# A change to a kernel

A Trainium2 kernel in raw Bass. Each change is traced through the code before it is run; then its result is given, and at the end why.

## The inputs

From the reference program:

~~~python
kernel_name = 'mk_gnn_preln_d4_gnn_r8_20fe96'
~~~

The reference program's inputs, by name, type and shape:

~~~text
x: float32 [6250, 128]
src: int32 [106250]
dst: int32 [106250]
L0_gnn_mlp_w1: float32 [256, 64]
L0_gnn_mlp_b1: float32 [64]
L0_gnn_mlp_w2: float32 [64, 1]
L0_gnn_mlp_b2: float32 [1]
L0_gnn_conv_w: float32 [128, 128]
L0_gnn_conv_b: float32 [128]
L1_gnn_W1: float32 [128, 256]
L1_gnn_b1: float32 [256]
L1_gnn_W2: float32 [256, 128]
L1_gnn_b2: float32 [128]
L2_gnn_Wm1: float32 [128, 256]
L2_gnn_bm1: float32 [256]
L2_gnn_Wm2: float32 [256, 128]
L2_gnn_bm2: float32 [128]
L2_gnn_Wn1: float32 [256, 256]
L2_gnn_bn1: float32 [256]
L2_gnn_Wn2: float32 [256, 128]
L2_gnn_bn2: float32 [128]
L3_gnn_W0: float32 [128, 128]
L3_gnn_b0: float32 [128]
L3_gnn_W1: float32 [128, 128]
L3_gnn_b1: float32 [128]
L3_gnn_W2: float32 [128, 128]
L3_gnn_b2: float32 [128]
~~~

## The kernel

This version passes the check below. Parts that the changes do not touch are left out, as marked.

~~~python
import concourse.bass as bass
from concourse import mybir
from contextlib import ExitStack
P = 128
N = 6250
E = 106250
D = 128
MH = 64
HID = 256
EPS = 1e-5
WIN_SHIFT = 7
NW = -(-N // P)
# ... lines 13 to 16 left out
STEPS = T + NW - 1
S = 4
# ... lines 19 to 22 left out
KEYS = 3
NORMS = 4
GROUPS = -(-STEPS // S)
KPAD = TPAD
# ... lines 27 to 33 left out
assert KPAD >= GROUPS * S and 1 << WIN_SHIFT == P
# ... lines 35 to 40 left out
RUN = 1024
RUN_TILES = RUN // P
RUNS = -(-E // RUN)
SLOTS = RUNS - 1
RA = RUNS // S
COLS = RUNS * RUN_TILES
SCATTERS = COLS // S
DUMP = (1 << SRC_BITS) - 1
HALVES = ((0, 25), (25, DB))
HALF_C = 25
AR = 5
LAYERS = 6
EARLY = [[], [], []]
UNITS = []
for n, (w0, w1) in enumerate(SETS):
    UNITS += [(0, SPARE + n, 0, DB, "spare")] + [(0, w, 0, DB, "whole") for w in range(w0, w1)]
    UNITS += [(1, w, c0, c1, "early") for b0, b1, c0, c1 in EARLY[n] for w in range(b0, b1)]
LATE_C = {w: max((c1 for one in EARLY for b0, b1, c0, c1 in one if b0 <= w < b1), default=0) for w in range(DB)}
for q in range(1, LAYERS):
    UNITS += [(q, SPARE, 0, DB, "spare")]
    UNITS += [(q, w, LATE_C[w], DB, "late") if q == 1 and LATE_C[w] else (q, w, 0, DB, "whole") for w in range(DB)]
FIRST = {q: UNITS.index((q, SPARE, 0, DB, "spare")) for q in range(LAYERS)}
# ... lines 63 to 68 stand in the diff
    if value > 0:
        eng.wait_ge(sem, value)
def pipeline(count, stages):
    for at in range(count + max(lag for lag, _ in stages)):
        for lag, stage in stages:
            if 0 <= at - lag < count:
                stage(at - lag)
def build(nc, a, out):
    f32, i32, bf16, f16 = mybir.dt.float32, mybir.dt.int32, mybir.dt.bfloat16, mybir.dt.float16
    ALU, ACT, AX = mybir.AluOpType, mybir.ActivationFunctionType, mybir.AxisListType
    ENG = mybir.EngineType
    table = nc.dram_tensor("table", (NW * P, MH + D), f32, kind="Internal").ap()
    h_rows = nc.dram_tensor("h_rows", (GROUPS, P, S * D), f32, kind="Internal").ap()
    low_list = nc.dram_tensor("low_list", (KPAD, P), bf16, kind="Internal").ap()
    edge_list = [nc.dram_tensor(n, (TPAD, P), i32, kind="Internal").ap() for n in ("src_list", "dst_list")]
    key_list = nc.dram_tensor("key_list", (KPAD, P), f32, kind="Internal").ap()
    adj = nc.dram_tensor("adj", (BLOCKS * P << ROW_BITS, 1), f16, kind="Internal").ap()
    adj_rows = adj.rearrange("(w p r) o -> w p (r o)", p=P, r=1 << ROW_BITS)
    with ExitStack() as ctx, ExitStack() as early:
        def sb(name, shape, dt=f32, at=ctx):
            return at.enter_context(nc.sbuf_tensor(name, shape, dt))
        def sem(name):
            return ctx.enter_context(nc.semaphore(name))
# ... lines 92 to 128 left out
        key_row = room[:, 0:KEYS * RUN].rearrange("p (r t e) -> p r t e", r=KEYS, t=RUN_TILES)
        assert KEYS * RUN <= DB * P // 2
# ... lines 131 to 134 left out
        w_down = {n: sb("w_" + n, [P, 2, D]) for n in ("L1_gnn_W2", "L2_gnn_Wm2", "L2_gnn_Wn2")}
        b_row = {n: sb("b_" + n, [P, D]) for n in ("L0_gnn_conv_b", "L1_gnn_b2", "L2_gnn_bm2", "L2_gnn_bn2",
                                                   "L3_gnn_b0", "L3_gnn_b1", "L3_gnn_b2")}
        b_col = {n: sb("b_" + n, [P, 2]) for n in ("L1_gnn_b1", "L2_gnn_bm1", "L2_gnn_bn1")}
        b_mlp1 = sb("b_mlp1", [P, MH])
        w_mlp2 = sb("w_mlp2", [P, MH])
        b_mlp2 = sb("b_mlp2", [P, 1])
        half_b2 = sb("half_b2", [P, 1])
        src_of = sb("src_of", [P, KPAD], i32, early)
        local_dst = sb("local_dst", [P, KPAD], f32, early)
        window_of = sb("window_of", [P, KPAD], i32, early)
        weight = sb("weight", [P, KPAD], f32, early)
        tile_of = sb("tile_of", [P, TC], i32, early)
        dst_mlp = sb("dst_mlp", [P, NB, PARTS, MH], bf16, early)
        key = sb("key", [P, KPAD], f32, early)
        chunk_of = sb("chunk_of", [P, KPAD], f32, early)
# ... lines 151 to 165 stand in the diff
        in_sets = sb("in_sets", [P, EARLIER, TC], f32, early)
        in_sets_p = sb("in_sets_p", [P, EARLIER], f32, early)
        last_window_i = sb("last_window_i", [P, TC], i32, early)
        last_window = sb("last_window", [P, TC], f32, early)
        last_step = sb("last_step", [P, TC], f32, early)
        tile_iota = sb("tile_iota", [P, TC], f32, early)
        new_weight = sb("new_weight", [P, 2, S], f32, early)
        rest = sb("rest", [P, 2, S], f32, early)
        weight_parts = sb("weight_parts", [P, 2, S, PARTS + 1], bf16, early)
        logit = sb("logit", [P, 2, S], f32, early)
        tanh_half = sb("tanh_half", [P, 2, S], f32, early)
        h = sb("h", [P, NB, D], f32, early)
        with ExitStack() as first:
            step_iota = sb("step_iota", [P, KPAD], f32, first)
            window_f = sb("window_f", [P, KPAD], f32, first)
            under_rows = sb("under_rows", [P, RING * S * (MH + D) - 2 * KPAD], f32, first)
            lists = sb("lists", [P, 2, TC, P], i32, first)
            carried = sb("carried", [P, SLOTS * RUN_TILES], f32, first)
            spare_row = sb("spare_row", [P, SLOTS, RUN_TILES], f32, first)
# ... lines 185 to 205 left out
        early.close()
# ... lines 207 to 219 left out
        zero16 = slot_of[:, :, :].rearrange("p w j -> p (w j)").bitcast(f16)
        rows_i = lists[:, :, :, :]
        spot = acc.ap().rearrange("p b d -> p (b d)")
        REACHED = TC * KPAD // 2
        reached = spot[:, 0:REACHED].bitcast(bf16).rearrange("p (c k) -> p c k", c=TC)
        rows_f = spot[:, 0:2 * TC * P].rearrange("p (e c j) -> p e c j", e=2, c=TC)
        rows_s = rows_f.bitcast(i32)
        low_i = spot[:, 2 * TC * P:3 * TC * P].bitcast(i32).rearrange("p (c j) -> p c j", c=TC)
        low_b = spot[:, 3 * TC * P:3 * TC * P + TC * P // 2].bitcast(bf16).rearrange("p (c j) -> p c j", c=TC)
        rows_n = rows_f
        src_i, dst_i = (rows_n[:, e, :, :].rearrange("p c j -> p (c j)").bitcast(i32) for e in range(2))
        src_mlp = spot[:, REACHED:REACHED + NW * MH].rearrange("p (b m) -> p b m", b=NW)
        assert 3 * TC * P + TC * P // 2 <= REACHED and REACHED + NW * MH <= NB * D
        ps = ctx.enter_context(nc.psum_tensor("ps", [P, 4096], f32))
        BANK = 512
# ... lines 235 to 241 stand in the diff
            "p r h (s t c) -> p r h s t c", s=S // 2, t=PARTS)
        ps_node_t = ps[:, 0:2 * BANK].rearrange("p (r n) -> p r n", r=2)
        ps_node = ps[:, 2 * BANK:4 * BANK].rearrange("p (r b d) -> p r b d", r=2, b=MB)
        ps_tile_halves = ps[:, 4 * BANK:6 * BANK].rearrange("p (h k) -> p h k", h=2)[:, :, 0:KPAD // 2]
        ps_tile_t = ps[:, 6 * BANK:6 * BANK + TC]
        ps_needed = ps[:, 7 * BANK:7 * BANK + EARLIER]
        ps_edges = ps[:, 4 * BANK:4 * BANK + 2 * TC * P].rearrange("p (e k) -> p e k", e=2)
        ps_changes = ps[:, 4 * BANK:6 * BANK].rearrange("p (h k) -> p h k", h=2)[:, :, 0:KPAD // 2]
        ps_runs = ps_changes
        ps_keys = ps[:, 4 * BANK:4 * BANK + KPAD]
        ps_carry_b = ps[:, 6 * BANK:6 * BANK + SLOTS]
        ps_carry_p = ps[:, 7 * BANK:7 * BANK + 1]
        ps_sum = [ps[:, k * BANK:k * BANK + PARTS * D] for k in range(3)]
        ps_turn = ps[:, 3 * BANK:3 * BANK + 2 * D].rearrange("p (n d) -> p n d", n=2)
        ps_up = ps[:, 4 * BANK:4 * BANK + 2 * D].rearrange("p (h d) -> p h d", h=2)
        ps_down = ps[:, 5 * BANK:5 * BANK + D]
# ... lines 258 to 263 left out
        LAYER = [GCN1, MESSAGE, UPDATE, GCN3A, GCN3B, GCN3C]
# ... lines 265 to 267 left out
        iotas = sem("iotas")
        prep = sem("prep")
# ... lines 270 to 314 left out
        in_sets_set = sem("in_sets_set")
        combined = sem("combined")
        spared = sem("spared")
        needed_counted = sem("needed_counted")
        needed_set = sem("needed_set")
        rows_n_set = sem("rows_n_set")
        nat_turned = sem("nat_turned")
        nat_set = sem("nat_set")
        nat_changes = sem("nat_changes")
        changed_set = sem("changed_set")
        runs_counted = sem("runs_counted")
        keys_set = sem("keys_set")
        keys_turned = sem("keys_turned")
        key_rows_set = sem("key_rows_set")
        keys_stored = sem("keys_stored")
        key_row_in = [sem(f"key_row_in{j}") for j in range(KEYS)]
# ... lines 331 to 336 stand in the diff
        gathered = [sem(f"gathered{j}") for j in range(RING)]
        onehots = sem("onehots")
        rows_kept = [sem(f"rows_kept{j}") for j in range(RING)]
        rows_back = [sem(f"rows_back{j}") for j in range(RING)]
        low_in = [sem(f"low_in{j}") for j in range(LOW)]
        low_turned = sem("low_turned")
        spread = sem("spread")
        picking = sem("picking")
        picked = sem("picked")
        measured = sem("measured")
        degrees_set = sem("degrees_set")
        summed = sem("summed")
        added = sem("added")
        e_turned = sem("e_turned")
        e_turned_sb = sem("e_turned_sb")
        e_dst = sem("e_dst")
# ... lines 353 to 373 left out
        d_root = sem("d_root")
        d_own = sem("d_own")
        out_set = sem("out_set")
        out_stored = sem("out_stored")
        NODE_LOADS = 5
        LOADS = len(w_conv) + len(w_up) + len(w_down) + 1 + len(b_row) + 2 * len(b_col)
        STEPS_READ = 8
        CLEARING = 20
        block = ctx.enter_context(nc.Block())
        def node_blocks(i):
            return i * MB, min((i + 1) * MB, NW)
        def rows_gathered(eng, g):
            eng.wait_ge(gathered[g % RING], 16 * S * (g // RING + 1))
        def counted(g):
            return range(COLS * g // GROUPS, COLS * (g + 1) // GROUPS)
        def runs_begun(g):
# ... lines 390 to 395 stand in the diff
        def windows(g, engine):
            at = window_of[READ_FROM:READ_FROM + 1, bass.ds(g * S, S)]
            return nc.values_load_multi_w_load_instructions(
                at, engines=[engine], min_val=0, max_val=NW - 1,
                skip_runtime_bounds_check_because="a step's window is at most the last one, as the merge path has it")[1]
        def pieces_of(c0, c1, kind):
            if kind in ("spare", "whole"):
                return HALVES
            return ((c0, c1),) if c1 - c0 <= HALF_C else ((c0, (c0 + c1) // 2), ((c0 + c1) // 2, c1))
        PIECES = [(u, c0, c1) for u, (q, w, u0, u1, kind) in enumerate(UNITS) if kind != "spare" or q == 0
                  for c0, c1 in pieces_of(u0, u1, kind)]
        PIECE = {(u, c0): n for n, (u, c0, c1) in enumerate(PIECES)}
        LAST_PIECE = {u: n for n, (u, c0, c1) in enumerate(PIECES)}
        SPARE_PIECES = {}
        for n, (u, c0, c1) in enumerate(PIECES):
            if UNITS[u][4] == "spare":
# ... lines 412 to 419 left out
        def _(sp):
# ... lines 421 to 456 left out
            for g in range(GROUPS):
                rows_gathered(sp, g)
                sp.dma_start(h_rows[g].rearrange("p (s d) -> p s d", s=S), rows_0[:, g % RING, :, MH:MH + D]).then_inc(rows_kept[g % RING], 16)
                for n in runs_begun(g + 3) if g + 3 < GROUPS else ():
# ... lines 461 to 465 left out
            for j in range(RING):
                sp.wait_ge(rows_kept[j], 16 * len(range(j, GROUPS, RING)))
            sp.wait_ge(inverses_split, 1)
            for g in range(GROUPS):
# ... lines 470 to 472 left out
                after(sp, summed, GROUPS + g - RING + 1 if g >= RING else 0)
                sp.dma_start(rows[:, g % RING, :, :].rearrange("p s d -> p (s d)"), h_rows[g]).then_inc(rows_back[g % RING], 16)
            sp.wait_ge(added, GROUPS * S)
            for n, (u, c0, c1) in enumerate(PIECES):
                q, w, u0, u1, kind = UNITS[u]
                if kind == "spare" and c0 == 0:
# ... lines 479 to 481 left out
                    else:
                        sp.wait_ge(needed_set, 1)
                        at_least = sp.value_load(needed[0:1, w - SPARE:w - SPARE + 1], min_val=16 * RUN_TILES, max_val=16 * SCATTERS)
# ... lines 485 to 498 left out
                sp.dma_start(out[b * P:b * P + rows_here, :], x[0:rows_here, b, :]).then_inc(out_stored, 16)
            sp.wait_ge(node_table_stored, 32 * MC)
            sp.wait_ge(low_stored, 16)
            sp.wait_ge(lists_stored, 32)
            sp.wait_ge(out_stored, 16 * DB)
        @block.gpsimd
        def _(pool):
            nc.gpsimd.iota(step_iota[:, :], [[1, KPAD]], base=0, channel_multiplier=0,
                           allow_small_or_imprecise_dtypes=True).then_inc(iotas, 1)
            nc.gpsimd.iota(tile_iota[:, :], [[P, TC]], base=0, channel_multiplier=1,
                           allow_small_or_imprecise_dtypes=True).then_inc(iotas, 1)
            nc.gpsimd.iota(window_iota[:, :], [[1, P]], base=0, channel_multiplier=0,
                           allow_small_or_imprecise_dtypes=True).then_inc(iotas, 1)
            nc.gpsimd.memset(ones[:, :], 1.0).then_inc(iotas, 1)
            pool.wait_ge(iotas, 4)
            nc.gpsimd.affine_select(out=ident[:, :], in_=ones[:, :], compare_op=ALU.is_equal, fill=0.0, base=0,
# ... lines 515 to 521 stand in the diff
            nc.gpsimd.tensor_copy(window_iota_b[:, :], window_iota[:, :]).then_inc(iotas, 1)
# ... lines 523 to 529 stand in the diff
            nc.gpsimd.iota(dump[:, :], [[1, S]], base=DUMP * P, channel_multiplier=1 << ROW_BITS).then_inc(iotas, 1)
            nc.gpsimd.iota(dump_f[:, :].rearrange("p (r i) -> p r i", i=S), [[0, RUN_TILES], [1, S]], base=DUMP * P, channel_multiplier=1 << ROW_BITS,
                           allow_small_or_imprecise_dtypes=True).then_inc(iotas, 1)
            nc.gpsimd.iota(spare_row[:, :, :], [[1, SLOTS], [0, RUN_TILES]], base=SPARE * P, channel_multiplier=0,
                           allow_small_or_imprecise_dtypes=True).then_inc(iotas, 1)
            nc.gpsimd.iota(chunk_iota[:, :, :], [[0, PARTS], [1, DB]], base=0, channel_multiplier=0,
                           allow_small_or_imprecise_dtypes=True).then_inc(iotas, 1)
            nc.gpsimd.memset(ones_b, 1.0).then_inc(iotas, 1)
            nc.gpsimd.memset(zero16, 0.0).then_inc(zero_set, 1)
            pool.wait_ge(tile_of_set, 1)
            pool.wait_ge(lists_stored, 32)
            for e in range(2):
                for c in range(TC):
                    nc.gpsimd.indirect_dma_start(out=rows_s[:, e, c, :], out_offset=None, in_=edge_list[e][:, :],
                                                 in_offset=bass.IndirectOffsetOnAxis(ap=tile_of[:, c:c + 1], axis=0)).then_inc(steps_in, 16)
            def gather(g):
# ... lines 546 to 551 left out
            def scatter(g):
                pool.wait_ge(deduped, g // RUN_TILES + 1)
# ... lines 554 to 560 left out
            for g in range(GROUPS):
# ... lines 562 to 566 left out
        def _(act):
# ... lines 568 to 582 left out
            def relu_nodes(i):
                b0, b1 = node_blocks(i)
                act.wait_ge(node_fed, i + 1)
                nc.scalar.activation(h[:, b0:b1, :], node_pre[:, i % 2, 0:b1 - b0, :], ACT.Relu).then_inc(h_set, 1)
            def copy_nodes(i):
# ... lines 588 to 590 left out
                nc.scalar.activation(node_t[:, i % 2, 0:(b1 - b0) * P], ps_node_t[:, i % 2, 0:(b1 - b0) * P], ACT.Relu).then_inc(node_turned_sb, 1)
            def take_first_part(i):
                b0, b1 = node_blocks(i)
                act.wait_ge(src_mlp_set, i + 1)
                nc.scalar.copy(dst_mlp[:, b0:b1, 0, :], ps_node[:, i % 2, 0:b1 - b0, MH:2 * MH]).then_inc(first_parts, 1)
            pipeline(MC, [(2, take_first_part), (0, relu_nodes), (0, copy_nodes)])
            def copy_onehot(g):
                act.wait_ge(e_turned, g + 1)
                after(act, e_dst, g - 1)
                nc.scalar.copy(onehot_t[:, g % 2], ps_onehot_t[:, g % 2]).then_inc(e_turned_sb, 1)
            def gelu_group(g):
                act.wait_ge(e_pre, g + 1)
                after(act, e_scaled, g - 1)
                nc.scalar.activation(gelu[:, g % 2], pre[:, g % 2], ACT.Gelu).then_inc(e_gelu, 1)
            def tanh_group(g):
                act.wait_ge(e_logit, g + 1)
                after(act, e_weight, g - 1)
                nc.scalar.activation(tanh_half[:, g % 2], logit[:, g % 2], ACT.Tanh, bias=half_b2[:, 0:1],
# ... lines 609 to 621 stand in the diff
                after(act, onehots, GROUPS + g - 1 if g > 1 else 0)
                for s in range(S):
                    k = g * S + s
                    last = nc.scalar.activation(distance[:, g % 2, s, :], window_iota[:, :], ACT.Abs, bias=local_dst[:, k:k + 1], scale=-1.0)
                last.then_inc(measured, 1)
            def weigh(g):
                act.wait_ge(picked, g + 1)
                act.wait_ge(measured, g + 1)
                after(act, summed, GROUPS + g - SUMS + 1 if g >= SUMS else 0)
                for s in range(S):
                    last = nc.scalar.activation(onehot[:, g % SUMS, s, :], distance[:, g % 2, s, :], ACT.Relu, bias=norm[:, g % NORMS, s:s + 1],
                                                scale=-4.0)
                last.then_inc(onehots, 1)
            act.wait_ge(inverses_split, 1)
            pipeline(GROUPS, [(0, measure), (1, weigh)])
            def scale_sums(i):
                b0, b1 = node_blocks(i)
                act.wait_ge(conv_fed, i + 1)
                for b in range(b0, b1):
                    last = nc.scalar.activation(node_pre[:, i % 2, b - b0, :], node_pre[:, i % 2, b - b0, :], ACT.Copy, scale=dinv[:, 0, b:b + 1])
# ... lines 642 to 650 left out
            def keep_norms(i):
                b0, b1 = node_blocks(i)
                act.wait_ge(conv_normed, i + 1)
                nc.scalar.activation(parts[0][:, b0:b1, 0, :], conv_norm[:, i % 2, 0:b1 - b0, :], ACT.Relu).then_inc(conv_first, 1)
                for b in range(b0, b1):
                    last = nc.scalar.activation(acc[:, b, :], conv_norm[:, i % 2, b - b0, :], ACT.Relu, scale=dinv[:, 1, b:b + 1])
                last.then_inc(conv_kept, 1)
            pipeline(MC, [(0, scale_sums), (3, keep_norms), (0, copy_sums), (2, take_roots)])
# ... lines 659 to 663 left out
            def copy_source(q, w):
# ... lines 665 to 667 left out
                if LAYER[q]["kind"] == "message":
                    nc.scalar.activation(source_t[:, 0, :], ps_turn[:, 0, :], ACT.Relu).then_inc(d_turned_sb, 1)
                    act.wait_ge(sourced, n + 1)
                    nc.scalar.activation(acc[:, w, :], source[:, 0, :], ACT.Relu).then_inc(acc_set, 1)
# ... lines 672 to 675 left out
            def relu_hidden(q, w):
                if "up" in LAYER[q]:
                    act.wait_ge(d_upped, uppings(q) + w + 1)
                    after(act, d_multiplied, q * DB + w)
                    for half in range(2):
                        last = nc.scalar.activation(hidden[:, half, :], ps_up[:, half, :], ACT.Relu,
                                                    bias=LAYER[q]["up_b"][:, half:half + 1])
# ... lines 683 to 696 left out
        def _(pe):
            pe.wait_ge(iotas, 18)
# ... lines 699 to 709 left out
            nc.tensor.matmul(ps_needed, ones[:, :], in_sets_p[:, :], start=True, stop=True).then_inc(needed_counted, 1)
# ... lines 711 to 733 left out
            pipeline(MC, [(0, turn_nodes), (1, multiply_nodes), (1, turn_steps)])
# ... lines 735 to 741 left out
            ends = dst_nat[:, RUN_TILES - 1:RUN_TILES - 1 + RUN_TILES * SLOTS:RUN_TILES]
# ... lines 743 to 753 left out
            for k in range(2):
                in_half = changed[:, k * (KPAD // 2):(k + 1) * (KPAD // 2)]
                nc.tensor.matmul(ps_runs[:, k, :], upto, in_half, start=True, stop=False)
                to, of = (t.rearrange("p (n t) -> p n t", t=RUN_TILES) for t in (ps_runs[:, k, :], in_half))
                for d in range(1, RUN_TILES):
                    nc.tensor.matmul(to[:, :, d:], ones_b, of[:, :, 0:RUN_TILES - d], start=False, stop=False)
# ... lines 760 to 762 left out
            for c in range(TC):
                last = nc.tensor.transpose(ps_keys[:, c * P:(c + 1) * P], key[:, c * P:(c + 1) * P], ident[:, :])
# ... lines 765 to 798 left out
            def sum_rows(g):
                pe.wait_ge(onehots, GROUPS + g + 1)
# ... lines 801 to 810 left out
            pipeline(GROUPS, [(4, sum_degrees), (1, dst_half), (0, turn_onehots)])
            add_no_degrees(False)
            pe.wait_ge(inverses_split, 1)
            pipeline(GROUPS, [(0, spread_inverses), (2, sum_rows)])
            pe.wait_ge(added, GROUPS * S)
# ... lines 816 to 831 left out
            pipeline(MC, [(0, turn_sums), (1, multiply_sums)])
            def add_sources(u, c0, c1):
                q, w, u0, u1, kind = UNITS[u]
                for c in range(c0, c1):
                    if c == u0:
                        after(pe, reduced, u - 2)
                    if q > 0 and kind == "spare":
# ... lines 839 to 846 left out
                        continue
# ... lines 848 to 852 left out
                    if kind == "early" and c in (u0, u1 - 2, u1 - 1):
# ... lines 854 to 856 left out
                    last = nc.tensor.matmul(ps_sum[u % 3], halves[:, n % AR, c - at, :],
                                            parts[q % 2][:, c, :, :].rearrange("p t d -> p (t d)"),
                                            start=(c == u0), stop=(kind in ("spare", "early") and c == u1 - 1))
# ... lines 860 to 927 left out
        def _(dve):
# ... lines 929 to 937 left out
            nc.vector.memset(key[:, COLS:KPAD], 0.0)
            nc.vector.memset(place[:, COLS:KPAD], 0)
# ... lines 940 to 943 left out
            dve.wait_ge(iotas, 18)
            link(nc.vector.scalar_tensor_tensor(last_step[:, :], last_window[:, :], float(NW - 1), tile_iota[:, :],
                                                ALU.min, ALU.add))
# ... lines 947 to 949 left out
            for n in range(EARLIER):
                last = nc.vector.tensor_scalar(in_sets[:, n, :], last_window[:, :], float(SETS[n][1]), None, ALU.is_lt)
            link(last)
            nc.vector.tensor_reduce(in_sets_p[:, :], in_sets[:, :, :], AX.X, ALU.add).then_inc(in_sets_set, 1)
            def node_stats_of(n):
# ... lines 955 to 961 left out
                nc.vector.tensor_scalar(node_rstd[:, b0:b1], node_moments[:, b0:b1, 1], EPS, None, ALU.add).then_inc(variances, 1)
# ... lines 963 to 981 left out
            link(nc.vector.tensor_scalar(needed[:, :], needed[:, :], float(16 * RUN_TILES), float(16 * RUN_TILES), ALU.mult, ALU.add))
# ... lines 983 to 989 left out
            def norm_nodes(i):
# ... lines 991 to 993 left out
                for b in range(b0, b1):
                    last = nc.vector.tensor_scalar(node_pre[:, i % 2, b - b0, :], x[:, b, :], node_moments[:, b, 0:1], node_rstd[:, b:b + 1],
                                                   ALU.subtract, ALU.mult)
                last.then_inc(node_fed, 1)
            def take_src(i):
                b0, b1 = node_blocks(i)
                dve.wait_ge(node_multiplied, i + 1)
                nc.vector.tensor_tensor(src_mlp[:, b0:b1, :], ps_node[:, i % 2, 0:b1 - b0, 0:MH],
                                        b_mlp1[:, :].unsqueeze(1).to_broadcast([P, b1 - b0, MH]), ALU.add).then_inc(src_mlp_set, 1)
# ... lines 1003 to 1016 left out
            def take_steps(i):
                if i == STEPS_READ:
                    dve.wait_ge(edges_turned, 1)
                    link(nc.vector.tensor_copy(src_of[:, :], ps_edges[:, 0, :]))
                    nc.vector.scalar_tensor_tensor(local_dst[:, :], window_f[:, :], -float(P), ps_edges[:, 1, :],
                                                   ALU.mult, ALU.add).then_inc(steps_set, 1)
            dve.wait_ge(node_weights_in, 16 * NODE_LOADS)
            pipeline(MC, [(2, take_src), (0, norm_nodes), (0, read_steps), (2, split_nodes), (3, take_steps)])
# ... lines 1025 to 1027 left out
            link(nc.vector.tensor_scalar(half_b2[:, :], b_mlp2[:, :], 0.5, None, ALU.mult))
            dve.wait_ge(nat_turned, 1)
            nc.vector.tensor_copy(key[:, :], ps_edges[:, 0, :])
# ... lines 1031 to 1034 left out
            of_runs = dst_nat[:, RUN_TILES:COLS].rearrange("p (n t) -> p n t", t=RUN_TILES)
            in_runs = carried[:, :].rearrange("p (n t) -> p n t", t=RUN_TILES)
            nc.vector.tensor_copy(carry_p[0:SLOTS, :], ps_carry_p[0:SLOTS, :])
            nc.vector.tensor_tensor(in_runs, of_runs, ps_carry_b.unsqueeze(2).to_broadcast([P, SLOTS, RUN_TILES]), ALU.is_equal)
            link(nc.vector.tensor_scalar(late[:, :], ps_carry_b, float(P * SETS[0][1]), None, ALU.is_ge))
            for n in range(1, EARLIER):
                link(nc.vector.scalar_tensor_tensor(late[:, :], ps_carry_b, float(P * SETS[n][1]), late[:, :], ALU.is_ge, ALU.add))
            link(nc.vector.scalar_tensor_tensor(spare_row[:, :, :], late[:, :].unsqueeze(2).to_broadcast([P, SLOTS, RUN_TILES]), float(P),
                                                spare_row[:, :, :], ALU.mult, ALU.add))
            link(nc.vector.tensor_tensor(spare_row[:, :, :], spare_row[:, :, :], of_runs, ALU.subtract))
            link(nc.vector.tensor_tensor(spare_row[:, :, :], spare_row[:, :, :], in_runs, ALU.mult))
            link(nc.vector.tensor_tensor(of_runs, of_runs, spare_row[:, :, :], ALU.add))
            nc.vector.tensor_copy(src_i[:, :], key[:, :])
# ... lines 1048 to 1053 left out
            link(nc.vector.tensor_scalar(src_i[:, :], src_i[:, :], DUMP * P, None, ALU.bitwise_and))
            def by_tile(t):
                return t[:, 0:COLS].rearrange("p (a i r) -> p a i r", i=S, r=RUN_TILES)
            def by_group(t):
                return t[:, 0:COLS].rearrange("p (a r i) -> p a i r", i=S, r=RUN_TILES)
            for half in range(0, RA, 7):
                last = nc.vector.tensor_tensor(by_group(place)[:, half:min(half + 7, RA)], by_tile(dst_i)[:, half:min(half + 7, RA)],
                                               by_tile(src_i)[:, half:min(half + 7, RA)], ALU.bitwise_or)
            link(last)
            for k in range(2):
                at = COLS - 1 - (1 - k) * S
                last = nc.vector.copy_predicated(place[:, at:at + 1], pad[:, k:k + 1], dump[:, S - 1:S])
            link(last)
            dve.wait_ge(runs_counted, 1)
            by_half = key[:, :].rearrange("p (h k) -> p h k", h=2)
            nc.vector.scalar_tensor_tensor(by_half, ps_runs, float(1 << ROW_BITS), by_half, ALU.mult, ALU.add).then_inc(keys_set, 1)
# ... lines 1070 to 1075 stand in the diff
                due[0] += 1
                n, r = t // RUN_TILES, t % RUN_TILES
# ... lines 1078 to 1089 stand in the diff
                    compare()
# ... lines 1091 to 1102 stand in the diff
                for s in range(S):
                    k = g * S + s
                    last = nc.vector.tensor_scalar(onehot_b[:, g % HELD, s, :], window_iota_b[:, :], local_dst[:, k:k + 1], None, ALU.is_equal)
                last.then_inc(onehots, 1)
                compare_for(g)
            def add_halves(g):
                dve.wait_ge(e_dst, g + 1)
                after(dve, e_gelu, g - 1)
                rows_gathered(dve, g)
                nc.vector.tensor_tensor(pre[:, g % 2], ps_mlp[:, g % 2, 0:S, :], rows_0[:, g % RING, :, 0:MH], ALU.add).then_inc(e_pre, 1)
            def reduce_logits(g):
                dve.wait_ge(e_gelu, g + 1)
                nc.vector.tensor_tensor(scaled[:, g % 2], gelu[:, g % 2], w_mlp2[:, :].unsqueeze(1).to_broadcast([P, S, MH]),
                                        ALU.mult).then_inc(e_scaled, 1)
                dve.wait_ge(e_scaled, g + 1)
                after(dve, e_tanh, g - 1)
                nc.vector.tensor_reduce(logit[:, g % 2], scaled[:, g % 2], AX.X, ALU.add).then_inc(e_logit, 1)
            def write_weights(g):
                dve.wait_ge(e_tanh, g + 1)
                now, left, split = new_weight[:, g % 2], rest[:, g % 2], weight_parts[:, g % 2]
                nc.vector.tensor_scalar(now, tanh_half[:, g % 2], 0.5, 0.5, ALU.mult, ALU.add).then_inc(splitting, 1)
                compare_for(g + 4, 1)
                dve.wait_ge(splitting, g * 4 + 1)
                nc.vector.tensor_copy(weight[:, g * S:(g + 1) * S], now)
                after(dve, summed, g - 1)
                nc.vector.tensor_copy(split[:, :, 0], now).then_inc(splitting, 1)
                compare_for(g + 4, 1)
                dve.wait_ge(splitting, g * 4 + 2)
                nc.vector.tensor_tensor(left, now, split[:, :, 0], ALU.subtract).then_inc(splitting, 1)
                compare_for(g + 4, 1)
                dve.wait_ge(splitting, g * 4 + 3)
                nc.vector.tensor_copy(split[:, :, 1], left).then_inc(splitting, 1)
                compare_for(g + 4, 1)
# ... lines 1136 to 1141 stand in the diff
                nc.vector.tensor_tensor(deg[:, :, 0], deg[:, :, 0], deg[:, :, part], ALU.add).then_inc(inverses, 1)
                dve.wait_ge(inverses, part)
            both = deg[:, :, 0:PARTS + 1:PARTS].rearrange("p b c -> p c b")
            nc.vector.tensor_scalar(deg_ok[:, :, :], both, 1.0, 0.0, ALU.add, ALU.is_gt)
            nc.vector.tensor_scalar(dinv[:, :, :], both, 1.0, 1e-30, ALU.add, ALU.max).then_inc(inverses, 1)
            dve.wait_ge(degree_roots, 1)
            nc.vector.reciprocal(dinv[:, :, :], dinv[:, :, :]).then_inc(inverses, 1)
            dve.wait_ge(inverses, PARTS + 1)
            nc.vector.tensor_tensor(dinv[:, :, :], dinv[:, :, :], deg_ok[:, :, :], ALU.mult).then_inc(inverses, 1)
            dve.wait_ge(inverses, PARTS + 2)
            link(nc.vector.tensor_copy(inv_parts[:, 0, :], dinv[:, 0, 0:DB]))
            link(nc.vector.tensor_tensor(inv_left[:, :], dinv[:, 0, 0:DB], inv_parts[:, 0, :], ALU.subtract))
            link(nc.vector.tensor_copy(inv_parts[:, 1, :], inv_left[:, :]))
            nc.vector.tensor_tensor(inv_parts[:, 2, :], inv_left[:, :], inv_parts[:, 1, :], ALU.subtract).then_inc(inverses_split, 1)
            nc.vector.tensor_scalar(carry_of[0:SLOTS, :], chunk_iota[0:SLOTS, 0, :], -float(P), carry_p[0:SLOTS, 0:1], ALU.mult, ALU.add)
            link(nc.vector.tensor_tensor(h[:, 0:NW, :], h[:, 0:NW, :], dinv[:, 0, 0:NW].unsqueeze(2).to_broadcast([P, NW, D]), ALU.mult))
            def turn_low(g):
                dve.wait_ge(low_in[g % LOW], 16 * (g // LOW + 1))
                after(dve, spread, g - 1)
                nc.vector.tensor_scalar(low_t[:, g % 2, :, :].rearrange("p s e -> p (s e)"), low_row[:, g % LOW, :], tile_iota[:, 0:1], None,
                                        ALU.is_equal).then_inc(low_turned, 1)
            def pick(g):
                j = g % 2
                dve.wait_ge(spread, g + 1)
                for s in range(S):
                    k = g * S + s
                    last = nc.vector.scalar_tensor_tensor(inv_all[:, s, :, :], chunk_iota[:, :, :], chunk_of[:, k:k + 1],
                                                          ps_inv[:, j, s // 2, s % 2, :, :], ALU.is_equal, ALU.mult,
                                                          accum_out=inv_src[:, j, s:s + 1])
                last.then_inc(picking, 1)
                dve.wait_ge(picking, g + 1)
                after(dve, onehots, GROUPS + g - NORMS + 1 if g >= NORMS else 0)
                nc.vector.tensor_tensor(norm[:, g % NORMS, :], inv_src[:, j, :], weight[:, g * S:(g + 1) * S], ALU.mult).then_inc(picked, 1)
            def add_products(g, window):
                dve.wait_ge(summed, GROUPS + g + 1)
                for s in range(S):
                    after(dve, added, g * S + s - 1)
                    to = (acc, h)[s % 2][:, bass.ds(window[s], 1), :].rearrange("p o d -> p (o d)")
                    nc.vector.tensor_tensor(to, to, products[:, g % SUMS, s, :], ALU.add).then_inc(added, 1)
            dve.wait_ge(cleared, NW)
            for g in range(GROUPS + SUMS):
                window = windows(g - SUMS, ENG.DVE) if g >= SUMS else None
                if g < GROUPS:
                    turn_low(g)
                if 0 < g <= GROUPS:
# ... lines 1187 to 1189 left out
            dve.wait_ge(added, GROUPS * S)
# ... lines 1191 to 1195 left out
            def add_sums(i):
                b0, b1 = node_blocks(i)
                after(dve, conv_turned, i - 1)
                nc.vector.tensor_tensor(node_pre[:, i % 2, 0:b1 - b0, :], acc[:, b0:b1, :], h[:, b0:b1, :], ALU.add).then_inc(conv_fed, 1)
            def add_result(i):
                b0, b1 = node_blocks(i)
                dve.wait_ge(conv_multiplied, i + 1)
                nc.vector.tensor_tensor(x[:, b0:b1, :], x[:, b0:b1, :], ps_node[:, i % 2, 0:b1 - b0, :], ALU.add).then_inc(conv_taken, 1)
# ... lines 1204 to 1210 left out
                nc.vector.tensor_scalar(rstd[:, :], moments[:, :, 1], EPS, None, ALU.add).then_inc(conv_variances, 1)
            def norm_result(i):
# ... lines 1213 to 1215 left out
                own(nc.vector.tensor_tensor(rstd[:, 0:b1 - b0], rstd[:, 0:b1 - b0], dinv[:, 1, b0:b1], ALU.mult))
                for b in range(b0, b1):
                    last = nc.vector.tensor_scalar(conv_norm[:, i % 2, b - b0, :], x[:, b, :], moments[:, b - b0, 0:1], rstd[:, b - b0:b - b0 + 1],
                                                   ALU.subtract, ALU.mult)
# ... lines 1220 to 1229 left out
            pipeline(MC, [(4, split_result), (0, add_sums), (3, norm_result), (2, add_result)])
            dve.wait_ge(conv_written, MC)
            dve.wait_ge(zeroed, 16 * (BLOCKS + 1))
            for w in range(DB):
                nc.vector.tensor_scalar(slot_of[0:SLOTS, w, :], window_iota_b[0:SLOTS, :], carry_of[0:SLOTS, w:w + 1], None,
                                        ALU.is_equal).then_inc(slotted, 1)
# ... lines 1236 to 1240 left out
            def normalize_block(w, into):
                step(nc.vector.bn_stats(stats_d[:, :], x[:, w, :]))
                step(nc.vector.bn_aggr(moments_d[:, :], stats_d[:, :]))
                nc.vector.tensor_scalar(rstd_d[:, :], moments_d[:, 1:2], EPS, None, ALU.add).then_inc(d_var, 1)
# ... lines 1245 to 1247 left out
                return nc.vector.tensor_scalar(into, x[:, w, :], moments_d[:, 0:1], rstd_d[:, 0:1], ALU.subtract, ALU.mult)
            def reduce_sum(u, into):
                nc.vector.tensor_reduce(into, ps_sum[u % 3].rearrange("p (t d) -> p d t", t=PARTS), AX.X, ALU.add).then_inc(reduced, 1)
# ... lines 1251 to 1266 left out
            def combine(k, u):
                for half, (c0, c1) in enumerate(HALVES):
# ... lines 1269 to 1272 left out
                    else:
                        dve.wait_ge(combined, 2 * k)
                        nc.vector.tensor_tensor(spare_sum[:, c0:c1, :], spare_sum[:, c0:c1, :], halves[:, n % AR, 0:c1 - c0, :],
                                                ALU.add).then_inc(combined, 1)
            def take_early(u):
# ... lines 1278 to 1280 left out
                step(nc.vector.scalar_tensor_tensor(acc[:, w, :], summed_f[:, :], dinv[:, 1, w:w + 1], acc[:, w, :], ALU.mult, ALU.add))
            def take_sums(u):
# ... lines 1283 to 1293 left out
                if kind == "message":
                    step(nc.vector.scalar_tensor_tensor(norm_d[:, :], summed_f[:, :], inv, acc[:, w, :], ALU.mult, ALU.add))
                    step(nc.vector.scalar_tensor_tensor(x[:, w, :], norm_d[:, :], 0.0, x[:, w, :], ALU.max, ALU.add))
                    normalize_block(w, source[:, 0, :]).then_inc(sourced, 1)
                else:
                    nc.vector.scalar_tensor_tensor(source[:, 0, :], summed_f[:, :], inv, acc[:, w, :], ALU.mult, ALU.add).then_inc(sourced, 1)
            def set_table(q, w):
# ... lines 1301 to 1308 left out
                if kind == "gcn1":
                    taken(nc.vector.tensor_scalar(table_d[:, :], ps_down, inv, None, ALU.mult))
                elif kind == "message":
                    taken(nc.vector.tensor_tensor(table_d[:, :], ps_down, b_row["L2_gnn_bm2"][:, :], ALU.add))
                elif kind == "update":
                    taken(nc.vector.tensor_tensor(x[:, w, :], x[:, w, :], ps_down, ALU.add))
                    step(nc.vector.tensor_tensor(x[:, w, :], x[:, w, :], b_row["L2_gnn_bn2"][:, :], ALU.add))
                    dve.wait_ge(acc_set, w + 1)
                    step(nc.vector.tensor_tensor(x[:, w, :], x[:, w, :], acc[:, w, :], ALU.add))
                    step(normalize_block(w, norm_d[:, :]))
                    step(nc.vector.tensor_scalar(table_d[:, :], norm_d[:, :], 0.0, inv, ALU.max, ALU.mult))
                elif kind == "gcn3":
                    taken(nc.vector.tensor_tensor(norm_d[:, :], ps_down, one["b"][:, :], ALU.add))
                    step(nc.vector.tensor_scalar(table_d[:, :], norm_d[:, :], 0.0, inv, ALU.max, ALU.mult))
                else:
                    taken(nc.vector.tensor_tensor(x[:, w, :], x[:, w, :], ps_down, ALU.add))
                    nc.vector.tensor_tensor(x[:, w, :], x[:, w, :], one["b"][:, :], ALU.add).then_inc(out_set, 1)
                    return
                if kind == "gcn1":
                    step(nc.vector.scalar_tensor_tensor(acc[:, w, :], table_d[:, :], inv, b_row["L1_gnn_b2"][:, :], ALU.mult, ALU.add))
                elif kind != "message":
                    step(nc.vector.tensor_scalar(acc[:, w, :], table_d[:, :], inv, None, ALU.mult))
# ... lines 1331 to 1357 left out
~~~

## The check

Each version is built for the chip and then run in the instruction-level simulator with its race detector on. The run must end, and the outputs must be finite and agree with the reference within bounds. A version can fail by a data race, a semaphore race, a deadlock, NaN or inf, wrong values, a read of memory that it has not written, or a refusal by the build. The simulator fills memory that was never written with NaN and refuses most reads of bytes that still belong to an earlier tile. The race detector takes semaphore waits and drains, with what follows from them, as order. Queue order serves between TensorE's matmuls and transposes, except in the row-tile case below; on another engine it does not order a compute instruction's write after an earlier compute instruction's read, whatever the distance. It also counts as data races, when nothing orders them, two engines on one PSUM bank and 32-partition quadrant, reads included; two matmuls from different row tiles of one tiling mode into one bank and quadrant; and two Pool instructions in which different Q7 cores both read or both write the same 16 partitions, the cores being counted from each operand's start partition. A wait on an engine's compute instruction covers its earlier compute instructions. Most reads of SBUF or PSUM bytes last written under another tensor's name are refused, padding included.

## Change 1, to the kernel above

~~~diff
--- before.py
+++ after.py
@@ -63,6 +63,8 @@
 UNIT_OF = {unit[:2]: u for u, unit in enumerate(UNITS) if unit[4] in ("whole", "late")}
 BATCH_SHIFT = 5
 BATCH = S * RUN_TILES
+CROSS = 6
+BEHIND = 16
 NOT_FIRST = 2 * RUN
 assert 1 << BATCH_SHIFT == S * RUN_TILES and RUNS % S == 0 and SLOTS <= P and DB <= DUMP and GROUPS * S <= KPAD and COLS <= KPAD
 def after(eng, sem, value):
@@ -151,15 +153,16 @@
         chunk_iota = sb("chunk_iota", [P, PARTS, DB], f32, early)
         inv_parts = sb("inv_parts", [P, PARTS, DB], bf16, early)
         inv_left = sb("inv_left", [P, DB], f32, early)
-        same = [sb(f"same{k}", [P, RUN_TILES - 1 + k, P], bf16, early) for k in range(2)]
+        same = [sb(f"same{k}", [P, CROSS - 1 + k, P], bf16, early) for k in range(2)]
         count = sb("count", [P, 2, BATCH], f32, early)
+        cross = sb("cross", [P, 2, BATCH], f32, early)
         keep = sb("keep", [P, BATCH], i32, early)
         dumped = sb("dumped", [P, BATCH], i32, early)
         dump = sb("dump", [P, S], i32, early)
         carry_p = sb("carry_p", [P, 1], f32, early)
         dump_f = sb("dump_f", [P, BATCH], f32, early)
         pad = sb("pad", [P, 2], i32, early)
-        first_weight = sb("first_weight", [P, RUN_TILES, P], bf16, early)
+        first_weight = sb("first_weight", [P, CROSS, P], bf16, early)
         window_iota = sb("window_iota", [P, P], f32, early)
         ident_b = sb("ident_b", [P, P], bf16, early)
         ones = sb("ones", [P, P], f32, early)
@@ -235,7 +238,8 @@
         products = ps[:, 0:SUMS * BANK].rearrange("p (r s d) -> p r s d", r=SUMS, s=S)
         ps_onehot_t = ps[:, 0:2 * BANK].bitcast(bf16).rearrange("p (r n) -> p r n", r=2)[:, :, 0:S * P].rearrange(
             "p r (s e) -> p r s e", s=S)
-        ps_weight = ps[:, 2 * BANK:4 * BANK].rearrange("p (t e) -> p t e", t=RUN_TILES)
+        ps_weight = ps[:, 6 * BANK + BANK // 2:8 * BANK].rearrange("p (t e) -> p t e", t=CROSS)
+        ps_distance = ps[:, 2 * BANK:4 * BANK].rearrange("p (t e) -> p t e", t=RUN_TILES)
         ps_mlp = ps[:, 4 * BANK:6 * BANK].rearrange("p (r s m) -> p r s m", r=2, m=MH)
         ps_deg = ps[:, 6 * BANK:6 * BANK + NW * (PARTS + 1)]
         ps_inv = ps[:, 4 * BANK:8 * BANK].rearrange("p (r h n) -> p r h n", r=2, h=2)[:, :, :, 0:S // 2 * PARTS * DB].rearrange(
@@ -331,6 +335,9 @@
         deduped = sem("deduped")
         deduping = sem("deduping")
         compared = sem("compared")
+        distant = sem("distant")
+        crossed = sem("crossed")
+        cross_clear = sem("cross_clear")
         zeroed = sem("zeroed")
         zero_set = sem("zero_set")
         scattered = [sem(f"scattered{s}") for s in range(S)]
@@ -390,6 +397,7 @@
             return [t // RUN_TILES for t in counted(g) if t % RUN_TILES == 0]
         def load_keys(eng, n):
             after(eng, compared, RUN_TILES * (n - KEYS + 1))
+            after(eng, crossed, (RUN_TILES - CROSS) * (n - KEYS + 1))
             eng.dma_start(key_row[:, n % KEYS, :, :].rearrange("p t e -> p (t e)"),
                           key_list[n * RUN_TILES:(n + 1) * RUN_TILES, :].rearrange("t e -> (t e)").partition_broadcast(P)
                           ).then_inc(key_row_in[n % KEYS], 16)
@@ -515,7 +523,7 @@
                                     pattern=[[-1, P]], channel_multiplier=1).then_inc(iotas, 1)
             nc.gpsimd.affine_select(out=upto[:, :], in_=ones[:, :], compare_op=ALU.is_ge, fill=0.0, base=0,
                                     pattern=[[1, P]], channel_multiplier=-1).then_inc(iotas, 1)
-            nc.gpsimd.affine_select(out=first_weight[:, RUN_TILES - 1, :], in_=ones[:, :], compare_op=ALU.is_ge, fill=float(NOT_FIRST), base=0,
+            nc.gpsimd.affine_select(out=first_weight[:, CROSS - 1, :], in_=ones[:, :], compare_op=ALU.is_ge, fill=float(NOT_FIRST), base=0,
                                     pattern=[[1, P]], channel_multiplier=-1).then_inc(iotas, 1)
             pool.wait_ge(iotas, 7)
             nc.gpsimd.tensor_copy(ident_b[:, :], ident[:, :]).then_inc(iotas, 1)
@@ -523,7 +531,7 @@
             nc.gpsimd.affine_select(out=shift[:, :], in_=ident[:, :], compare_op=ALU.not_equal, fill=-1.0, base=1,
                                     pattern=[[-1, P]], channel_multiplier=1).then_inc(iotas, 1)
             nc.gpsimd.memset(corner, 0.0).then_inc(iotas, 1)
-            nc.gpsimd.memset(first_weight[:, 0:RUN_TILES - 1, :], 1.0).then_inc(iotas, 1)
+            nc.gpsimd.memset(first_weight[:, 0:CROSS - 1, :], 1.0).then_inc(iotas, 1)
             pool.wait_ge(iotas, 12)
             nc.gpsimd.affine_select(out=corner, in_=corner, compare_op=ALU.not_equal, fill=-1.0, base=1 - P,
                                     pattern=[[-P, P]], channel_multiplier=1).then_inc(iotas, 1)
@@ -609,13 +617,29 @@
                                      scale=0.5).then_inc(e_tanh, 1)
             act.wait_ge(weights_in, 16 * LOADS)
             act.wait_ge(steps_set, 1)
+            def compare_earlier(g):
+                for t in counted(g):
+                    n, r = t // RUN_TILES, t % RUN_TILES
+                    batch, i = n // S, n % S
+                    if r < CROSS:
+                        continue
+                    done = n * (RUN_TILES - CROSS) + r - CROSS
+                    act.wait_ge(key_row_in[n % KEYS], 16 * (n // KEYS + 1))
+                    after(act, deduped, batch - 1)
+                    after(act, crossed, done)
+                    nc.scalar.activation(ps_distance[:, 0:r, :], key_row[:, n % KEYS, 0:r, :], ACT.Abs, bias=key[:, t:t + 1],
+                                         scale=-1.0).then_inc(distant, 1)
+                    act.wait_ge(distant, done + 1)
+                    nc.scalar.activation(ps_distance[:, 0:r, :], ps_distance[:, 0:r, :], ACT.Relu, bias=ones[:, 0:1], scale=-1.0,
+                                         accum_out=cross[:, batch % 2, r * S + i:r * S + i + 1]).then_inc(crossed, 1)
             def clear_sums(g):
                 if g == CLEARING:
                     act.wait_ge(low_stored, 16)
                     act.wait_ge(zero_set, 1)
                 if 0 <= g - CLEARING < NW:
                     nc.scalar.copy(acc[:, g - CLEARING, :], zero16[:, 0:D]).then_inc(cleared, 1)
-            pipeline(GROUPS, [(1, copy_onehot), (3, tanh_group), (2, gelu_group), (0, clear_sums)])
+            act.wait_ge(cross_clear, 1)
+            pipeline(GROUPS, [(1, copy_onehot), (3, tanh_group), (2, gelu_group), (0, clear_sums), (0, compare_earlier)])
             act.wait_ge(inverses, PARTS)
             nc.scalar.activation(dinv[:, :, :], dinv[:, :, :], ACT.Sqrt).then_inc(degree_roots, 1)
             def measure(g):
@@ -1070,6 +1094,7 @@
             dve.wait_ge(keys_turned, 1)
             nc.vector.tensor_copy(key_rows[:, :, :].rearrange("p c j -> p (c j)"), ps_keys).then_inc(key_rows_set, 1)
             link(nc.vector.tensor_copy(ps_weight, first_weight[:, :, :]))
+            nc.vector.memset(cross[:, :, :], 0.0).then_inc(cross_clear, 1)
             due = [0]
             def compare():
                 t = due[0]
@@ -1078,12 +1103,13 @@
                 batch, i = n // S, n % S
                 if r == 0:
                     dve.wait_ge(key_row_in[n % KEYS], 16 * (n // KEYS + 1))
+                r0 = 0 if r < CROSS else r
                 after(dve, compared, t - 1)
-                nc.vector.scalar_tensor_tensor(same[r % 2][:, 0:r + 1, :], key_row[:, n % KEYS, 0:r + 1, :], key[:, t:t + 1],
-                                               ps_weight[:, RUN_TILES - 1 - r:RUN_TILES, :], ALU.is_equal, ALU.mult,
+                nc.vector.scalar_tensor_tensor(same[r % 2][:, 0:r + 1 - r0, :], key_row[:, n % KEYS, r0:r + 1, :], key[:, t:t + 1],
+                                               ps_weight[:, CROSS - 1 - r + r0:CROSS, :], ALU.is_equal, ALU.mult,
                                                accum_out=count[:, batch % 2, r * S + i:r * S + i + 1]).then_inc(compared, 1)
-                if r == RUN_TILES - 1 and i == S - 1:
-                    dedupe(batch)
+                if t % BATCH == BEHIND and t > BATCH:
+                    dedupe(batch - 1)
             def compare_for(g, most=COLS):
                 stop = COLS * (min(g, GROUPS - 1) + 1) // GROUPS
                 for k in range(min(most, stop - due[0])):
@@ -1091,12 +1117,15 @@
             def dedupe(b):
                 of, at = count[:, b % 2], place[:, b * BATCH:(b + 1) * BATCH]
                 dve.wait_ge(compared, BATCH * (b + 1))
+                dve.wait_ge(crossed, (RUN_TILES - CROSS) * S * (b + 1))
+                nc.vector.tensor_tensor(of, of, cross[:, b % 2], ALU.add).then_inc(deduping, 1)
+                dve.wait_ge(deduping, b * 3 + 1)
                 nc.vector.tensor_scalar(keep[:, :], of, float(NOT_FIRST), -1.0, ALU.is_lt, ALU.mult)
                 nc.vector.scalar_tensor_tensor(dumped[:, :], of, float(NOT_FIRST), dump_f[:, :], ALU.is_ge, ALU.mult)
                 nc.vector.tensor_scalar(count16[:, b * BATCH:(b + 1) * BATCH], of, float(NOT_FIRST), None, ALU.min).then_inc(deduping, 1)
-                dve.wait_ge(deduping, b * 2 + 1)
+                dve.wait_ge(deduping, b * 3 + 2)
                 nc.vector.tensor_tensor(at, at, keep[:, :], ALU.bitwise_and).then_inc(deduping, 1)
-                dve.wait_ge(deduping, b * 2 + 2)
+                dve.wait_ge(deduping, b * 3 + 3)
                 nc.vector.tensor_tensor(at, at, dumped[:, :], ALU.bitwise_or).then_inc(deduped, 1)
             def write_onehots(g):
                 after(dve, summed, g - HELD + 1)
@@ -1136,6 +1165,7 @@
                 dve.wait_ge(splitting, g * 4 + 4)
                 nc.vector.tensor_tensor(split[:, :, 2], left, split[:, :, 1], ALU.subtract).then_inc(e_weight, 1)
             pipeline(GROUPS, [(4, write_weights), (3, reduce_logits), (2, add_halves), (0, write_onehots)])
+            dedupe(COLS // BATCH - 1)
             dve.wait_ge(degrees_set, 2)
             link(nc.vector.tensor_copy(deg[:, 0:NW, :], ps_deg.rearrange("p (w c) -> p w c", w=NW)))
             for part in range(1, PARTS):
~~~

### Trace

1. The hunks in order.
- Constants `CROSS = 6`, `BEHIND = 16`.
- SBUF: `same[k]` shrinks to `CROSS - 1 + k` rows and `first_weight` to CROSS rows; new `cross` [P, 2, BATCH] f32.
- PSUM: `ps_weight` moves to `6 * BANK + BANK // 2:8 * BANK`; new `ps_distance` takes banks 2 and 3.
- Semaphores `distant`, `crossed`, `cross_clear`.
- `load_keys` gains a wait on `crossed`.
- Pool: two `first_weight` writes indexed by CROSS.
- ScalarE: stage `compare_earlier`; a wait on `cross_clear` before the pipeline.
- VectorE: memset of `cross`; `compare` narrows for r ≥ 6 and calls `dedupe` later; `dedupe` adds `cross`, with three `deduping` steps; a last `dedupe` follows the pipeline.

2. Numbers. RUN_TILES = 8, RUNS = 104, COLS = 832, BATCH = 32, 26 batches. T is left out. E/128 rounds up to 831, which as T gives STEPS = 879, GROUPS = 220; `KPAD >= GROUPS * S` agrees with KPAD near 896. `counted(g)` is then about 3.8 columns a group.

3. PSUM placement. `ps_weight` covers columns 3328 to 4095: 768 = 6 × 128, so the shape fits. It takes the upper half of bank 6 and all of bank 7. `ps_deg = ps[:, 6 * BANK:6 * BANK + NW * (PARTS + 1)]`. `write_weights` writes three parts of `split`, so PARTS = 3 and `ps_deg` has 196 columns, 3072 to 3267. The bytes are disjoint from `ps_weight`, and the bank is the same: bank 6.

4. Which compares read bank 6? The operand is `ps_weight[:, CROSS - 1 - r + r0:CROSS, :]`. Row j starts at 3328 + 128j, so rows 0 and 1 (3328 to 3583) lie in bank 6. For r = 0 to 3 the first row is 5, 4, 3, 2: bank 7 only. For r = 4 it is row 1, for r = 5 row 0: bank 6. For r = 6, 7, r0 = r gives row 5. So VectorE reads bank 6 on all 128 partitions at t = 4, 5, 12, 13, and so on to 828, 829.

5. Does TensorE write bank 6 in that span? The TensorE pipeline is `[(4, sum_degrees), (1, dst_half), (0, turn_onehots)]`, followed by `add_no_degrees(False)`. Afterwards VectorE does `dve.wait_ge(degrees_set, 2)` and copies `ps_deg` into `deg`. The bodies of `sum_degrees` and `add_no_degrees` are left out. The printed lines still fix part of it: `after(dve, summed, g - 1)` in `write_weights` guards the reuse of `weight_parts[:, g % 2]`, whose PARTS + 1 columns match the width per window of `ps_deg`, and `summed` counts GROUPS in this phase (later waits use `GROUPS + g`). So each group has a TensorE step that consumes `weight_parts`, and the only region of that width read afterwards is `ps_deg`, in bank 6.

6. Are those writes ordered against the compares? Take a middle trip `at` on VectorE. `write_weights(g)` with g = at − 4 waits for `summed` ≥ g − 1, which covers groups up to g − 2. It runs `compare_for(g + 4, 1)` four times and then increments `e_weight` to g + 1. TensorE's sum for group g needs those weights, so it follows that increment. The next compares come in `write_weights(g + 1)`: one precedes the `summed` wait, and the other three follow `summed` ≥ g, which covers group g − 1 only. `write_onehots` waits for `summed` ≥ g − HELD + 1, also a lagging count. `add_halves(g + 3)` waits for `e_dst` ≥ g + 4; on TensorE `dst_half(g + 3)` is issued in trip g + 4 right after `sum_degrees(g)`, so that wait covers it, but it stands after `write_weights(g + 1)` in the same VectorE trip g + 5. The `e_tanh` ≥ g + 2 wait leads through ScalarE back to VectorE's own logits. ScalarE's `copy_onehot(g + 3)`, earlier in that trip, waits for `e_turned` ≥ g + 4, which is TensorE trip g + 3 and covers `sum_degrees(g − 1)`. The compares inside `write_weights(g + 1)` therefore do not follow `sum_degrees(g)`.

7. The other direction: does `sum_degrees(g)` follow those compares? They are issued after the `e_weight` increment for g. In TensorE trip g + 4 the sum stands first, and the previous trip's `turn_onehots(g + 3)` depends on one-hots written in VectorE trip g + 3. The diff adds no TensorE wait on `compared`, and the old `ps_weight` in banks 2 and 3 needed none. About four consecutive columns are compared in each such window, so every second trip holds r = 4 or 5. The Trainium skill, "PSUM — Partial Sum Buffer", states that two engines on one bank and quadrant collide even at disjoint columns, and the check counts that as a data race. The pair is unordered by construction, on any schedule.

8. Does anything stop the run earlier? The copy into `ps_weight` follows `dve.wait_ge(keys_turned, 1)`, which covers earlier TensorE writes to banks 6 and 7, and earlier readers of the carry regions are on VectorE with `link` waits in between. The write is f32 across two banks, and a VectorE instruction has one PSUM tensor input. `ps_distance` is touched by ScalarE alone: `distant` ≥ done + 1 orders the read after the write, `crossed` ≥ done orders the next overwrite. `act.wait_ge(cross_clear, 1)` follows `keys_turned` through VectorE, which puts `key` and the earlier users of banks 2 and 3 on TensorE before it. Whether the builder accepts `accum_out` on this in-place activation is not printed.

9. `cross`. The memset precedes `cross_clear`. ScalarE writes columns r·4 + i for r = 6, 7, so 24 to 31; columns 0 to 23 stay zero. `done` runs 0, 1 for n = 0 and ends at 207; `crossed` ends at 208 = 2·4·26, the last `dedupe` wait. Reuse of slot `batch % 2` waits for `deduped` ≥ batch − 1, meaning `dedupe(batch − 2)` finished.

10. Deadlock? `dedupe(0)` runs at t = 48, `dedupe(24)` at t = 816, and the tail call handles batch 25: 26 calls. `dedupe(0)` needs `crossed` ≥ 8, column 31, in ScalarE trip 8, while VectorE is near trip 12. ScalarE trip 8 needs `e_logit` ≥ 6 and `e_pre` ≥ 7, both issued by VectorE trip 8. ScalarE batch 2 (t = 70) needs `deduped` ≥ 1, given at t = 48. `load_keys(n)` needs `crossed` ≥ 2(n − 2), run n − 3, whose keys are already loaded. The scatter waits other than the one on `deduped` are left out. The printed waits form no cycle.

11. `count` reuse. `dedupe(0)` reads slot 0 at t = 48; t = 64 rewrites it after `compared` ≥ 63, a wait on later VectorE instructions that covers the dedupe. Values: relu(1 − |a − b|) is 1 for equal integer keys and 0 otherwise, so `cross` supplies the rows 0 to r − 1 that the narrowed compare drops.

12. Weighing. Steps 8 to 11 close on printed waits. Steps 3 to 7 do not: VectorE reads of `ps_weight` rows 0 and 1 share bank 6 with the degree matmuls, unordered from the first summed groups on. The reservation is that `sum_degrees` is unprinted and could carry further waits. The forecast is a data race, a PSUM bank conflict, early in the edge pipeline.

Verdict before the run: it fails with a data race (chance of passing: 14 in 100).

### Result

The version failed with a data race.

~~~text
PsumBankConflict: PSUM bank conflict (core 0): DVE WRITE(ps) and the earlier PE WRITE(ps) both use PSUM bank 6, partitions 0-31, and nothing orders them: the earlier instruction is PE instruction #223 and engine DVE is only synchronized with PE instructions through #222.
Prior Instruction I-18081 :  PE Matmult wait:S[zero_set]>=1 out=[dt.float32@ps_set+3072:[[4096, 128], [1, 196]]] in=[dt.bfloat16@slot_of_set:[[6272, 128], [1, 196]], dt.bfloat16@slot_of_set:[[6272, 128], [1, 128]]] start_tensor_calc=True stop_tensor_calc=False tile_size=(128, 128) tile_position=(0, 0)  update:S[degrees_set]++1
Current Instruction I-72923 : DVE TensorCopy out=[dt.float32@ps_set+3328:[[4096, 128], [1, 768]]] in=[dt.bfloat16@first_weight_set:[[768, 128], [1, 768]]]  update:S[prep]++1
~~~

## Trying a fix

The PE matmult writes 196 columns from 3072, the size and place of `ps_deg`; it waits for `zero_set` and increments `degrees_set`, so it is likely the zero matmul that opens the degree sums. The DVE TensorCopy writes 768 columns from 3328: `first_weight` into `ps_weight`. Bank 6 spans 3072 to 3583, so both touch it. `keys_turned` covers PE only through #222; the matmul is #223. Step 8 passed this copy, while steps 3 to 7 named the shared bank for later compares. The moved `ps_weight` line set it off. A wait for this one matmul would leave those compares unordered, so a repair must take `ps_weight` out of bank 6. Bank 7 alone holds 512 / 128 = 4 rows, hence `CROSS = 4`; ScalarE then takes r = 4 to 7.

~~~diff
--- before.py
+++ after.py
@@ -64,5 +64,5 @@
 BATCH_SHIFT = 5
 BATCH = S * RUN_TILES
-CROSS = 6
+CROSS = 4
 BEHIND = 16
 NOT_FIRST = 2 * RUN
@@ -239,5 +239,5 @@
         ps_onehot_t = ps[:, 0:2 * BANK].bitcast(bf16).rearrange("p (r n) -> p r n", r=2)[:, :, 0:S * P].rearrange(
             "p r (s e) -> p r s e", s=S)
-        ps_weight = ps[:, 6 * BANK + BANK // 2:8 * BANK].rearrange("p (t e) -> p t e", t=CROSS)
+        ps_weight = ps[:, 7 * BANK:8 * BANK].rearrange("p (t e) -> p t e", t=CROSS)
         ps_distance = ps[:, 2 * BANK:4 * BANK].rearrange("p (t e) -> p t e", t=RUN_TILES)
         ps_mlp = ps[:, 4 * BANK:6 * BANK].rearrange("p (r s m) -> p r s m", r=2, m=MH)
~~~

Bank 7 has no printed TensorE writer between `keys_turned` and `inverses_split`, so copy and compares meet no matmul there. Every printed count follows `CROSS`: `crossed` now ends at 4 · 104 = 416, `same` holds 3 and 4 rows, and `ps_distance` still needs at most 7 of 8 rows. The SBUF total falls. What remains is the unprinted part: the later `dedupe` against the Pool scatters could deadlock, and the in-place activation with `accum_out` has not been run. Chance of passing: 70 in 100.

The patched version passed the check.

The run confirms that `ps_weight` in bank 7 only, with `CROSS = 4`, passes the check; it was not run on a chip. The patch cures the fault: the view no longer shares a bank with `ps_deg`. `CROSS = 4` moves the split: ScalarE now compares the earlier rows for r = 4 to 7 instead of r = 6 and 7, and VectorE keeps only row r for those. That a wait on the one matmul would leave the compares unordered rests on the left-out body of `sum_degrees`. The "must" above is too strong: waits that order each VectorE access to bank 6 against the degree matmuls, in both directions, would also remove the race (not run).

## Why change 1 failed

The rule comes from the Trainium skill, "PSUM — Partial Sum Buffer": two engines on one bank and quadrant collide even at disjoint columns. Before the change the copy went to banks 2 and 3, away from `ps_deg`, so it needed no order against the degree matmuls. If the two instructions overlap in time on a chip, that page gives error 1004 and a mostly dropped VectorE write (not run).

The trace in hindsight. Steps 3 and 5 decided it: they place `ps_weight` and the TensorE output `ps_deg` in one bank. The pair reported first was the fill of `ps_weight`, not a compare.

Step 8 is false in its conclusion about the copy: `keys_turned` covers earlier TensorE writes, and the matmul that collides is issued later. Step 12 is false in "Steps 8 to 11 close on printed waits" and "early in the edge pipeline": the conflict is at the copy, before VectorE's edge pipeline starts.

Step 5 rested on left-out bodies; the message confirms a TensorE write of the width and place that step 3 gave `ps_deg`. Steps 2 and 10 rested on a guessed T. The compares against `sum_degrees` (steps 6, 7) are not reported, and "unordered by construction, on any schedule" in step 7 is not shown, since that body is left out; the patched version has no such pair, because `ps_weight` leaves bank 6.

To carry over. When a PSUM view moves into another bank, check every access to the view, its first fill included, against every access, reads included, that another engine makes to the same bank and quadrant. A wait on one TensorE instruction says nothing about the matmul issued after it.
